# A change to a kernel

A Trainium2 kernel in raw Bass. Each change is traced through the code before it is run; then its result is given, and at the end why.

## The inputs

From the reference program:

~~~python
kernel_name = 'mk_gnn_resnorm_d1_gnn_r32_6c48cc'
~~~

The reference program's inputs, by name, type and shape:

~~~text
x: float32 [3125, 128]
src: int32 [100000]
dst: int32 [100000]
L0_gnn_Wq: float32 [2, 128, 128]
L0_gnn_bq: float32 [2, 128]
L0_gnn_Wk: float32 [2, 128, 128]
L0_gnn_bk: float32 [2, 128]
L0_gnn_Wv: float32 [2, 128, 128]
L0_gnn_bv: float32 [2, 128]
L0_gnn_Wo: float32 [2, 128, 128]
L0_gnn_bo: float32 [2, 128]
L0_gnn_Wpos: float32 [2, 128, 128]
L0_gnn_bpos: float32 [2, 128]
L0_gnn_Wdeg: float32 [2, 1, 128]
L0_gnn_bdeg: float32 [2, 128]
L0_gnn_ln1_g: float32 [2, 128]
L0_gnn_ln1_b: float32 [2, 128]
L0_gnn_ln2_g: float32 [2, 128]
L0_gnn_ln2_b: float32 [2, 128]
L0_gnn_W1: float32 [2, 128, 512]
L0_gnn_b1: float32 [2, 512]
L0_gnn_W2: float32 [2, 512, 128]
L0_gnn_b2: float32 [2, 128]
~~~

## The kernel

This version passes the check below. Parts that the changes do not touch are left out, as marked.

~~~python
import numpy as np
import concourse.bass as bass
from concourse import mybir
from contextlib import ExitStack
F32 = mybir.dt.float32
BF16 = mybir.dt.bfloat16
I32 = mybir.dt.int32
ALU = mybir.AluOpType
ACT = mybir.ActivationFunctionType
AX = mybir.AxisListType
N, E, D, H, L, FF = 3125, 100000, 128, 8, 2, 512
HD = D // H
P = 128
NT = -(-N // P)
NLAST = N - (NT - 1) * P
GC = 8
GE = GC * P
NG = -(-E // GE)
ELAST = E - (NG - 1) * GE
LAST_CHUNKS = -(-ELAST // P)
MW = D + H
SLOTS = 4
UN = 5
NU = NT // UN
FC = FF // P
LO = 64
HI = -(-N // LO)
HB = 28
NHB = NG * GC // HB
FOLD_AT = 3
CLOSING_ACT = 2
RESIDUAL_AT = {2: 3, 4: 2}
EPS = 1e-5
CLIP = 50.0
SCALE = float(HD) ** 0.5
MEAN_DEG = (E + N) / N
TOFF = 32
MAXPAIRS = NG * NT
WORD_BITS = 12
WORD = 1 << WORD_BITS
# ... lines 41 to 43 left out
def gnn_program(nc, x_d, src_d, dst_d, W, out_d):
    ctx = ExitStack()
    with ctx:
        def sb(name, shape, dt=F32):
            return ctx.enter_context(nc.sbuf_tensor(name, shape, dt))
        def sem(name):
            return ctx.enter_context(nc.semaphore(name))
        def spread(ap, axis, n):
            new = ap.unsqueeze(axis)
            shape = list(new.shape)
            shape[axis] = n
            return new.broadcast_to(shape)
        def sems(name, n=L):
            return [sem(f"{name}{i}") for i in range(n)]
        x = sb("x", [P, NT, D])
        qkv = sb("qkv", [P, NT, 3 * D])
        q_parts = sb("q_parts", [P, NT, 3 * D], BF16)
        acc = sb("acc", [P, NT, MW])
        x_first = qkv[:, :, 0:D]
        kv = sb("kv", [P, SLOTS, GC, 2 * D])
        dst_hi = sb("dst_hi", [NG, GE], BF16)
        dst_lo = sb("dst_lo", [NG, GE], BF16)
        dst_col = sb("dst_col", [P, GC, NG])
        src_idx = sb("src_idx", [P, GC, NG], I32)
        idx = sb("idx", [P, SLOTS, GC], I32)
        pair_tab = sb("pair_tab", [1, NG + 2], I32)
        dist = sb("dist", [P, GE], BF16)
        hotT = sb("hotT", [P, 2, GE], BF16)
        hot = sb("hot", [P, 2, GC, P])
        prod = sb("prod", [P, GE])
        dots = sb("dots", [P, GC * H])
        not_nan = sb("not_nan", [P, GC * H])
        clipped = sb("clipped", [P, GC * H])
        att = sb("att", [P, GC * H])
        msg = sb("msg", [P, 2, GC, MW])
        pick = sb("pick", [NG, 2, P], BF16)
        ident = sb("ident", [P, P])
        ones = sb("ones", [P, P])
        zeros = sb("zeros", [P, 512], BF16)
        below = sb("below", [NG, NG])
        node_row = sb("node_row", [P, NT * P])
        neg_node = sb("neg_node", [P, NT])
        is_node = sb("is_node", [P, NT])
        eps_col = sb("eps_col", [P, 1])
        wfold = sb("wfold", [P, L, 3 * D])
# ... lines 89 to 120 left out
        def row_buf(k, dt=F32):
            return kv_flat[0:NG, k * GE:(k + 1) * GE].bitcast(dt) if dt != F32 else kv_flat[0:NG, k * GE:(k + 1) * GE]
        src_i, dst_i, src_f, dst_f, tmp_f = row_buf(0, I32), row_buf(1, I32), row_buf(2), row_buf(3), row_buf(4)
        tmp_i = row_buf(5, I32)
        tmp_j = row_buf(6, I32)
# ... lines 126 to 133 left out
        EC = NG * GC
        def carve(at, a, b):
            return qf[:, at:at + a * b].rearrange("p (a b) -> p a b", b=b)
        hot_lo = [carve(i * LO * HB, LO, HB) for i in range(2)]
        hot_hi = [carve(2 * LO * HB + i * HI * HB, HI, HB) for i in range(2)]
        AT = 2 * (LO + HI) * HB
# ... lines 140 to 145 left out
        src_ci = qkv_flat[:, 2000:2000 + EC].bitcast(I32)
        lo_i = qkv_flat[:, 3000:3000 + EC].bitcast(I32)
        hi_i = qkv_flat[:, 4000:4000 + EC].bitcast(I32)
        self_dots, self_ok, self_clip, self_scores = (
            hot[:, 0, :, :].rearrange("p c n -> p (c n)")[:, k * NT * H:(k + 1) * NT * H] for k in range(4))
        hid = kv_flat[:, 0:UN * FF].rearrange("p (u f) -> p u f", u=UN)
        ps = ctx.enter_context(nc.psum_tensor("ps", [P, 8, 512], F32))
        qd = [ps[:, 2 * b:2 * b + 2, :].rearrange("p b n -> p (b n)") for b in range(2)]
        agg = ps[:, 4:6, 0:MW]
        dst_rows = ps[:, 6:8, :].rearrange("p b n -> p (b n)")
        tp = [ps[:, 5 + u % 3, 0:P] for u in range(UN)]
        wide = [ps[:, u, :] for u in range(UN)]
        cnt = ps[0:LO, 4, 0:HI]
        kv_tab = [nc.dram_tensor(f"kv_tab{l}", [NT * P, 2 * D], F32) for l in range(L)]
        rows_clear = sem("rows_clear")
        consts = sem("consts")
        edges_in = sem("edges_in")
        x_clear = sem("x_clear")
        x_in = sem("x_in")
        raw_in = sems("raw_in")
        kept_in = sems("kept_in")
        chain = sem("chain")
        src_rows = sem("src_rows")
        src_T = sem("src_T")
        dst_T = sem("dst_T")
        cols_read = sem("cols_read")
        hot_ready = sem("hot_ready")
        hot_used = sem("hot_used")
        dst_split = sem("dst_split")
        dst_parts = sem("dst_parts")
        ext_steps = sem("ext_steps")
        ext_ready = sem("ext_ready")
        npair_ready = sem("npair_ready")
        pair_ps = sem("pair_ps")
        tab_ready = sem("tab_ready")
        sq_ready = sem("sq_ready")
        sq_sum = sem("sq_sum")
        deg_sd = sem("deg_sd")
        f_pos = sem("f_pos")
# ... lines 185 to 206 left out
        q_rest = sem("q_rest")
        self_prod = sem("self_prod")
        self_dot = sem("self_dot")
        self_mask = sem("self_mask")
        self_att = sem("self_att")
        self_exp = sem("self_exp")
        self_msg = sem("self_msg")
        idx_ready = sems("idx_ready")
        kv_in = [sems(f"kv_in{l}_", SLOTS) for l in range(L)]
        row_ready = sems("row_ready")
        dist_done = sems("dist_done")
        hotT_ready = sems("hotT_ready")
        hotT_used = sems("hotT_used")
        prod_done = sems("prod_done")
        dot_done = sems("dot_done")
        mask_done = sems("mask_done")
        att_done = sems("att_done")
        exp_done = sems("exp_done")
        msg_done = sems("msg_done")
        gathering = sems("gathering")
        hot_done = sems("hot_done")
        agg_done = sems("agg_done")
        evac_done = sems("evac_done")
        rs_done = sem("rs_done")
        bo_added = sems("bo_added")
        b2_added = sems("b2_added")
        picked = sems("picked")
        ag_done = sems("ag_done")
        agT_ps = sems("agT_ps")
        agT_done = sems("agT_done")
        o_ps = sems("o_ps")
        x2_done = sems("x2_done")
        h_ps = sems("h_ps")
        h_done = sems("h_done")
        y_ps = sems("y_ps")
        y_b = sems("y_b")
# ... lines 243 to 249 left out
        NCONST = 11
        RAW_LOADS = 16
        KEPT_LOADS = 4
        def pair_words(eng, base):
            read = {}
            def word(d):
                if d not in read:
                    w = eng.value_load(pair_tab[0:1, bass.ds(base + d + 2, 1)], min_val=0, max_val=MAXPAIRS * WORD + WORD - 1)
                    least = 0 if isinstance(base, int) and base + d < 0 else 1
                    read[d] = (eng.snap((w >> WORD_BITS).with_bounds(min_val=least, max_val=MAXPAIRS)),
                               eng.snap((w & (WORD - 1)).with_bounds(min_val=1, max_val=MAXPAIRS + TOFF)))
                return read[d]
            return word
        def tile_of(eng, pr, shift):
            return eng.snap((pr + TOFF - shift).with_bounds(min_val=0, max_val=NT - 1))
        def after(eng, semaphore, n):
            if not isinstance(n, int) or n > 0:
                eng.wait_ge(semaphore, n)
        def pipelined(eng, *stages):
            def step(s, v):
                for lag, stage in stages:
                    if not isinstance(s, int) or 0 <= s - lag < NT:
                        stage(s - lag, (v - lag) % UN)
            peeled = 1 + -(-max(lag for lag, _ in stages) // UN)
            for s in range(peeled * UN):
                step(s, s % UN)
            with eng.Fori(peeled, NU) as i:
                for v in range(UN):
                    step(UN * i + v, v)
            for s in range(NT, NT + max(lag for lag, _ in stages)):
                step(s, s % UN)
        def straight(eng, *stages):
            for s in range(NT + max(lag for lag, _ in stages)):
                for lag, stage in stages:
                    if 0 <= s - lag < NT:
                        stage(s - lag, (s - lag) % UN)
        def at(t):
            return bass.ds(t, 1)
        @block.sync
        def _(sp):
            sp.wait_ge(rows_clear, 2)
            for rows, d in ((src_i, src_d), (dst_i, dst_d)):
                sp.dma_start(rows[0:NG - 1, :], d[0:(NG - 1) * GE].rearrange("(g e) -> g e", e=GE)).then_inc(edges_in, 16)
                sp.dma_start(rows[NG - 1:NG, 0:ELAST], d[(NG - 1) * GE:E].rearrange("(g e) -> g e", g=1)).then_inc(edges_in, 16)
            sp.dma_start(x[:, 0:NT - 1, :], x_d[0:(NT - 1) * P, :].rearrange("(t p) d -> p t d", p=P)).then_inc(x_in, 16)
            sp.wait_ge(x_clear, 1)
            sp.dma_start(x[0:NLAST, NT - 1, :], x_d[(NT - 1) * P:N, :]).then_inc(x_in, 16)
            for l in range(L):
                after(sp, f_done, l)
                def load(to, what, done=raw_in):
                    sp.dma_start(to, what).then_inc(done[l], 16)
                load(wpos, W["Wpos"][l])
                for n, k in enumerate(("Wq", "Wk", "Wv")):
                    load(wqkv[:, n * D:(n + 1) * D], W[k][l])
                for n, k in enumerate(("ln1_g", "ln1_b", "ln2_g", "ln2_b", "bpos", "bdeg")):
                    load(vecs[:, l, n:n + 1], W[k][l:l + 1, :].rearrange("a p -> p a"))
                load(vecs[:, l, 6:7], W["Wdeg"][l].rearrange("a p -> p a"))
                for n, k in enumerate(("bq", "bk", "bv")):
                    load(bqkv_row[:, n * D:(n + 1) * D], W[k][l:l + 1, :])
                load(w1, W["W1"][l])
                load(b1_row, W["b1"][l:l + 1, :])
            for l in range(L):
                load(wo[:, l, :], W["Wo"][l], kept_in)
                load(w2[:, l, :, :], W["W2"][l].rearrange("(c p) n -> p c n", p=P), kept_in)
                load(bo_bc[:, l, :], W["bo"][l, :].partition_broadcast(P), kept_in)
                load(b2_bc[:, l, :], W["b2"][l, :].partition_broadcast(P), kept_in)
            for l in range(L):
                table = kv_tab[l][:, :].rearrange("(t p) d -> p t d", p=P)
                with sp.Fori(0, NU) as i:
                    sp.wait_ge(qkv_done[l], UN * i + UN)
                    sp.dma_start(table[:, bass.ds(UN * i, UN), :], qkv[:, bass.ds(UN * i, UN), D:3 * D]).then_inc(tab_out[l], 16)
            sp.wait_ge(self_msg, L * NU)
            sp.wait_ge(q_rest, L * NU)
            sp.wait_ge(tab_out[L - 1], 16 * NU)
            sp.dma_start(x_first[:, 0:NT - 1, :], x_d[0:(NT - 1) * P, :].rearrange("(t p) d -> p t d", p=P)).then_inc(first_in, 16)
            sp.dma_start(x_first[0:NLAST, NT - 1, :], x_d[(NT - 1) * P:N, :]).then_inc(first_in, 16)
            with sp.Fori(0, NU - 1) as i:
                sp.wait_ge(fin_z, i + 1)
                sp.wait_ge(fin_z2, i + 1)
                sp.dma_start(out_d[bass.ds(UN * P * i, UN * P), :].rearrange("(t p) d -> p t d", p=P),
                             x[:, bass.ds(UN * i, UN), :]).then_inc(out_done, 16)
            sp.wait_ge(fin_z, NU)
            sp.wait_ge(fin_z2, NU)
            sp.dma_start(out_d[(NT - UN) * P:(NT - 1) * P, :].rearrange("(t p) d -> p t d", p=P),
                         x[:, NT - UN:NT - 1, :]).then_inc(out_done, 16)
            sp.dma_start(out_d[(NT - 1) * P:N, :], x[0:NLAST, NT - 1, :]).then_inc(out_done, 16)
            sp.wait_ge(out_done, 16 * (NU + 1))
        @block.gpsimd
        def _(pool):
            pool.memset(src_i, -1).then_inc(rows_clear, 1)
            pool.memset(dst_i, -1).then_inc(rows_clear, 1)
            pool.memset(x[:, NT - 1, :], 0.0).then_inc(x_clear, 1)
            pool.memset(ident[:, :], 0.0).then_inc(consts, 1)
            pool.wait_ge(consts, 1)
            pool.affine_select(out=ident[:, :], in_=ident[:, :], compare_op=ALU.not_equal, fill=1.0, base=0,
                               pattern=[[-1, P]], channel_multiplier=1).then_inc(consts, 1)
            pool.iota(lo_ref, pattern=[[1, LO], [0, HB]], base=0, channel_multiplier=0,
                      allow_small_or_imprecise_dtypes=True).then_inc(consts, 1)
            pool.iota(hi_ref, pattern=[[1, HI], [0, HB]], base=0, channel_multiplier=0,
                      allow_small_or_imprecise_dtypes=True).then_inc(consts, 1)
            pool.memset(ones[:, :], 1.0).then_inc(consts, 1)
            pool.memset(is_node[:, :], 1.0).then_inc(consts, 1)
            pool.memset(zeros[:, :], 0.0).then_inc(consts, 1)
            pool.wait_ge(consts, 7)
            pool.affine_select(out=is_node[:, :], in_=is_node[:, :], compare_op=ALU.is_ge, fill=0.0, base=N - 1,
                               pattern=[[-P, NT]], channel_multiplier=-1).then_inc(consts, 1)
            pool.affine_select(out=below[:, :], in_=ones[0:NG, 0:NG], compare_op=ALU.is_ge, fill=0.0, base=-1,
                               pattern=[[1, NG]], channel_multiplier=-1).then_inc(consts, 1)
            pool.iota(neg_node[:, :], pattern=[[-P, NT]], base=0, channel_multiplier=-1,
                      allow_small_or_imprecise_dtypes=True).then_inc(consts, 1)
            pool.iota(node_row[:, :], pattern=[[1, NT * P]], base=0, channel_multiplier=0,
                      allow_small_or_imprecise_dtypes=True).then_inc(consts, 1)
            pool.wait_ge(src_rows, 2)
            nc.gpsimd.tensor_scalar(tmp_f, dst_f, 0.0, float(2 * NT * P), ALU.is_lt, ALU.mult).then_inc(ext_steps, 1)
            pool.wait_ge(ext_steps, 1)
            nc.gpsimd.tensor_tensor(tmp_f, tmp_f, dst_f, ALU.add).then_inc(ext_steps, 1)
            for l in range(L):
                pool.wait_ge(raw_in[l], 16 * RAW_LOADS)
                nc.gpsimd.tensor_tensor(pos1, wpos, ident[:, :], ALU.add).then_inc(f_pos, 1)
            for l in range(L):
                pool.wait_ge(kept_in[l], 16 * KEPT_LOADS)
                with pool.Fori(0, NT) as t:
                    pool.wait_ge(z_done[2 * l], t + 1)
                    nc.gpsimd.tensor_tensor(x[:, at(t), :], x[:, at(t), :], bo_bc[:, l, :].unsqueeze(1), ALU.add).then_inc(bo_added[l], 1)
                pool.wait_ge(tab_out[l], 16 * NU)
                def gather(u, i, g, first=False, chunks=GC):
                    pool.wait_ge(idx_ready[l], g + 1)
                    if not first:
                        pool.wait_ge(msg_done[l], g - SLOTS + 1)
                    pool.sem_inc(gathering[l], 1)
                    for c in range(chunks):
                        pool.indirect_dma_start(kv[:, u, c, :], None, kv_tab[l][:, :],
                                                bass.IndirectOffsetOnAxis(ap=idx[:, u, c:c + 1], axis=0)).then_inc(kv_in[l][u], 16)
                for u in range(SLOTS):
                    gather(u, 0, u, first=True)
                with pool.Fori(1, NG // SLOTS) as i:
                    for u in range(SLOTS):
                        gather(u, i, SLOTS * i + u)
                for u in range(NG % SLOTS):
                    gather(u, NG // SLOTS, NG // SLOTS * SLOTS + u, chunks=LAST_CHUNKS if u == NG % SLOTS - 1 else GC)
                with pool.Fori(0, NT) as t:
                    pool.wait_ge(z_done[2 * l + 1], t + 1)
                    nc.gpsimd.tensor_tensor(x[:, at(t), :], x[:, at(t), :], b2_bc[:, l, :].unsqueeze(1), ALU.add).then_inc(b2_added[l], 1)
        @block.scalar
        def _(act):
            links = [0]
            def link(ins):
                links[0] += 1
                ins.then_inc(act_chain, 1)
                act.wait_ge(act_chain, links[0])
            def stats_sd(k):
                act.wait_ge(mv_done, 3 * k + 3)
                nc.scalar.activation(sd[:, :], var[:, :], ACT.Sqrt, bias=eps_col[:, :]).then_inc(sd_done, 1)
            def normalise(k):
                def stage(t, u):
                    after(act, tp_done[k], t - UN + 1)
                    nc.scalar.activation(z[:, u:u + 1, :], x[:, at(t), :], ACT.Identity,
                                         bias=nmr[:, at(t)], scale=rstd[:, at(t)]).then_inc(z_done[k], 1)
                return stage
            act.wait_ge(dst_split, 1)
            nc.scalar.activation(dst_hi[:, :], tmp_i, ACT.Copy, scale=float(P)).then_inc(dst_parts, 1)
            nc.scalar.activation(dst_lo[:, :], tmp_j, ACT.Copy).then_inc(dst_parts, 1)
            stats_sd(0)
            for l in range(L):
                act.wait_ge(f_posT_ps, l + 1)
                nc.scalar.activation(posT, ps[:, 5, 0:P], ACT.Copy).then_inc(f_posT, 1)
                link(nc.scalar.activation(cvec[:, 0:1], ps[:, 5, P:P + 1], ACT.Identity, bias=vecs[:, l, 4:5]))
                link(nc.scalar.activation(cvec[:, 1:2], cvec[:, 0:1], ACT.Identity, bias=vecs[:, l, 5:6]))
                nc.scalar.activation(c_bc, ones[:, :], ACT.Copy, scale=cvec[:, 1:2])
                nc.scalar.activation(wd_bc, ones[:, :], ACT.Copy, scale=vecs[:, l, 6:7]).then_inc(f_cols, 1)
                act.wait_ge(f_w_ps, l + 1)
                nc.scalar.activation(wfold[:, l, :], ps[:, 6, 0:3 * D], ACT.Copy, scale=vecs[:, l, 0:1]).then_inc(f_w, 1)
                nc.scalar.activation(w1g[:, l, :], w1, ACT.Copy, scale=vecs[:, l, 2:3])
                act.wait_ge(f_b_ps, l + 1)
                nc.scalar.activation(bfold[:, l, :], ps[:, 7, 0:3 * D], ACT.Copy)
                nc.scalar.activation(degw[:, l, :], ps[:, 5, 0:3 * D], ACT.Copy)
                nc.scalar.activation(b1f[:, l, :], ps[:, 6, 0:FC], ACT.Copy).then_inc(f_done, 1)
            act.wait_ge(nmr_done, 1)
            for t in range(UN):
                normalise(0)(t, t)
            act.wait_ge(sq_sum, 1)
            nc.scalar.activation(dcol[:, 1:2], ps[:, 7, 0:1], ACT.Sqrt, scale=1.0 / (N - 1)).then_inc(deg_sd, 1)
            for l in range(L):
                if l:
                    stats_sd(2 * l)
                act.wait_ge(nmr_done, 2 * l + 1)
                def copy_zT(t, u):
                    act.wait_ge(tp_done[2 * l], t + 1)
                    after(act, qkv_ps[l], t - UN + 1)
                    nc.scalar.activation(zT[:, u, :], tp[u], ACT.Copy).then_inc(zT_done[2 * l], 1)
                def normalise_next(t, u):
                    if not (l == 0 and isinstance(t, int) and t < UN):
                        normalise(2 * l)(t, u)
                pipelined(act, (0, normalise_next), (1, copy_zT))
                def pick_rows(g):
                    nc.scalar.activation(pick[:, bass.ds(g % 2, 1), :], spread(ident[0:NG, at(g)], 2, P), ACT.Copy).then_inc(picked[l], 1)
                pick_rows(0)
                pick_rows(1)
                with act.Fori(0, NU) as i:
                    tb = bass.ds(UN * i, UN)
                    act.wait_ge(qkv_done[l], UN * i + UN)
                    nc.scalar.activation(q_parts[:, tb, 0:D], qkv[:, tb, 0:D], ACT.Copy).then_inc(q_part[0], 1)
                with act.Fori(0, NU) as i:
                    tb = bass.ds(UN * i, UN)
                    act.wait_ge(q_rest, l * NU + i + 1)
                    nc.scalar.activation(q_parts[:, tb, D:2 * D], acc[:, tb, 0:D], ACT.Copy).then_inc(q_part[1], 1)
                act.sem_inc(hotT_used[l], 2)
                act.sem_inc(hotT_ready[l], 1)
                if l == 0:
                    act.wait_ge(tab_ready, 1)
                def one_hots(word, d, g):
                    a = word(d - 1)[0]
                    b, shift = word(d)
                    act.wait_ge(row_ready[l], g + 1)
                    pick_rows(g + 2)
                    with act.Fori(a, b) as pr:
                        t = tile_of(act, pr, shift)
                        act.wait_ge(hotT_ready[l], pr + 1)
                        nc.scalar.activation(dist[:, :], dst_rows, ACT.Abs, bias=neg_node[:, at(t)]).then_inc(dist_done[l], 1)
                        act.wait_ge(dist_done[l], pr + 1)
                        act.wait_ge(hotT_used[l], pr + 1)
                        nc.scalar.activation(hotT[:, bass.ds(pr % 2, 1), :], dist[:, :], ACT.Relu, bias=1.0, scale=-1.0).then_inc(hotT_ready[l], 1)
                def weights(u, g):
                    act.wait_ge(att_done[l], g + 1)
                    nc.scalar.activation(msg[:, u % 2, :, D:MW], att[:, :].rearrange("p (c h) -> p c h", h=H), ACT.Exp,
                                         scale=1.0 / SCALE).then_inc(exp_done[l], 1)
                word = pair_words(act, 0)
                one_hots(word, 0, 0)
                act.wait_ge(self_att, l + 1)
                nc.scalar.activation(acc[:, :, D:MW], self_scores.rearrange("p (t h) -> p t h", h=H), ACT.Exp,
                                     scale=1.0 / SCALE).then_inc(self_exp, 1)
                one_hots(word, 1, 1)
                with act.Fori(0, NG // SLOTS) as i:
                    word = pair_words(act, SLOTS * i)
                    for u in range(SLOTS):
                        weights(u, SLOTS * i + u)
                        one_hots(word, u + 2, SLOTS * i + u + 2)
                weights(0, NG - 2)
                weights(1, NG - 1)
                def copy_agT(t, u):
                    act.wait_ge(agT_ps[l], t + 1)
                    after(act, o_ps[l], t - UN + 1)
                    nc.scalar.activation(zT[:, u, :], tp[u], ACT.Copy).then_inc(agT_done[l], 1)
                pipelined(act, (0, copy_agT))
                stats_sd(2 * l + 1)
                act.wait_ge(nmr_done, 2 * l + 1 + 1)
                def gelu(t, u):
                    act.wait_ge(h_ps[l], t + 1)
                    after(act, y_ps[l], t - UN + 1)
                    for c in range(FC):
                        last = nc.scalar.activation(hid[:, u, c * P:(c + 1) * P], wide[u][:, c * P:(c + 1) * P], ACT.Gelu,
                                                    bias=b1f[:, l, c:c + 1])
                    last.then_inc(h_done[l], 1)
                pipelined(act, (0, normalise(2 * l + 1)), (2, gelu))
            stats_sd(2 * L)
            act.wait_ge(nmr_done, 2 * L + 1)
            with act.Fori(0, NU) as i:
                for u in range(CLOSING_ACT):
                    t = at(UN * i + u)
                    last = nc.scalar.activation(x[:, t, :], x[:, t, :], ACT.Identity, bias=nmr[:, t], scale=rstd[:, t])
                last.then_inc(fin_z, 1)
        @block.vector
        def _(dve):
            links = [0]
            def link(ins):
                links[0] += 1
                ins.then_inc(chain, 1)
                dve.wait_ge(chain, links[0])
            def tile_stats(k, t):
                nc.vector.bn_stats(stats[:, at(t), :], x[:, at(t), :]).then_inc(st_done[k], 1)
            def variance(k):
                dve.wait_ge(st_done[k], NT)
                nc.vector.tensor_tensor(half_gap[:, :], stats[:, :, 1], stats[:, :, 4], ALU.subtract)
                nc.vector.tensor_tensor(mean2[:, :], stats[:, :, 1], stats[:, :, 4], ALU.add)
                nc.vector.tensor_tensor(sq_dev[:, :], stats[:, :, 2], stats[:, :, 5], ALU.add).then_inc(mv_done, 1)
                dve.wait_ge(mv_done, 3 * k + 1)
                nc.vector.scalar_tensor_tensor(out=gap2[:, :], in0=half_gap[:, :], scalar=0.25, in1=half_gap[:, :],
                                               op0=ALU.mult, op1=ALU.mult).then_inc(mv_done, 1)
                dve.wait_ge(mv_done, 3 * k + 2)
                nc.vector.scalar_tensor_tensor(out=var[:, :], in0=sq_dev[:, :], scalar=1.0 / D, in1=gap2[:, :],
                                               op0=ALU.mult, op1=ALU.add).then_inc(mv_done, 1)
            def scales(k):
                dve.wait_ge(sd_done, k + 1)
                nc.vector.reciprocal(rstd[:, :], sd[:, :]).then_inc(rstd_done, 1)
                dve.wait_ge(rstd_done, k + 1)
                nc.vector.scalar_tensor_tensor(out=nmr[:, :], in0=mean2[:, :], scalar=-0.5, in1=rstd[:, :],
                                               op0=ALU.mult, op1=ALU.mult).then_inc(nmr_done, 1)
            dve.sem_inc(self_dot, 1)
            link(nc.vector.memset(eps_col[:, :], EPS))
            link(nc.vector.memset(dev[:, :], 0.0))
            dve.wait_ge(edges_in, 64)
            nc.vector.tensor_copy(src_f, src_i).then_inc(src_rows, 1)
            nc.vector.tensor_copy(dst_f, dst_i).then_inc(src_rows, 1)
            nc.vector.tensor_single_scalar(tmp_i, dst_i, 7, ALU.arith_shift_right)
            nc.vector.tensor_single_scalar(tmp_j, dst_i, P - 1, ALU.bitwise_and).then_inc(dst_split, 1)
            dve.wait_ge(x_in, 32)
            for t in range(NT):
                tile_stats(0, t)
            variance(0)
            def cols(bank):
                return ps[:, bank:bank + 2, 0:4 * NG]
            dve.wait_ge(src_T, 1)
            link(nc.vector.tensor_copy(src_ci.rearrange("p (b n) -> p b n", b=2), cols(0)))
            link(nc.vector.tensor_single_scalar(lo_i, src_ci, LO - 1, ALU.bitwise_and))
# ... lines 554 to 557 left out
            dve.wait_ge(ext_steps, 2)
            nc.vector.tensor_reduce(ext[:, 0:1], tmp_f, AX.X, ALU.min).then_inc(ext_ready, 1)
            dve.wait_ge(ext_ready, 1)
            link(nc.vector.tensor_copy(ext_i[:, :], ext[:, :]))
# ... lines 562 to 566 left out
            nc.vector.tensor_copy(dst_col[:, :, :].rearrange("p (b c) g -> p b (c g)", b=2), cols(2)).then_inc(cols_read, 1)
            nc.vector.tensor_scalar(src_idx[:, :, :].rearrange("p (b c) g -> p b (c g)", b=2), cols(0), 0.0, None, ALU.max).then_inc(cols_read, 1)
            dve.wait_ge(pair_ps, 1)
            first_ps, count_ps, tile_ps = (ps[0:1, 7, 128 * k:128 * k + NG] for k in (1, 2, 3))
# ... lines 571 to 580 left out
            with dve.Fori(0, NHB // 2) as i:
                for b in range(2):
                    k = 2 * i + b
                    dve.wait_ge(hot_used, k + 1)
                    nc.vector.tensor_tensor(hot_lo[b], lo_ref, spread(src_lo[:, bass.ds(k * HB, HB)], 1, LO), ALU.is_equal)
                    nc.vector.tensor_tensor(hot_hi[b], hi_ref, spread(src_hi[:, bass.ds(k * HB, HB)], 1, HI), ALU.is_equal).then_inc(hot_ready, 1)
            dve.wait_ge(hot_used, NHB + 2)
            dve.wait_ge(consts, NCONST)
# ... lines 589 to 599 left out
            for l in range(L):
# ... lines 601 to 603 left out
                def fetch_idx(u, g):
                    nc.vector.tensor_copy(idx[:, u, :], src_idx[:, :, bass.ds(g, 1)].rearrange("p c o -> p (c o)")).then_inc(idx_ready[l], 1)
                if l == 0:
                    dve.wait_ge(cols_read, 2)
# ... lines 608 to 611 left out
                def add_products(t, u):
                    dve.wait_ge(qkv_ps[l], t + 1)
                    nc.vector.tensor_tensor(qkv[:, at(t), :], qkv[:, at(t), :], wide[u][:, 0:3 * D].unsqueeze(1), ALU.add).then_inc(qkv_done[l], 1)
                def degree_and_bias(t):
                    nc.vector.scalar_tensor_tensor(out=qkv[:, at(t), :], in0=degw[:, l + 1, :].unsqueeze(1), scalar=degn[:, at(t)],
                                                   in1=bfold[:, l + 1, :].unsqueeze(1), op0=ALU.mult, op1=ALU.add).then_inc(qkv_ahead, 1)
                def add_degree(t, u):
                    dve.wait_ge(qkv_ps[l], t + 1)
                    nc.vector.scalar_tensor_tensor(out=qkv[:, at(t), :], in0=degw[:, l, :].unsqueeze(1), scalar=degn[:, at(t)],
                                                   in1=wide[u][:, 0:3 * D].unsqueeze(1), op0=ALU.mult, op1=ALU.add).then_inc(qkv_deg, 1)
                def add_bias(t, u):
                    dve.wait_ge(qkv_deg, t + 1)
                    nc.vector.tensor_tensor(qkv[:, at(t), :], qkv[:, at(t), :], bfold[:, l, :].unsqueeze(1), ALU.add).then_inc(qkv_done[l], 1)
# ... lines 625 to 629 left out
                def blocks():
                    return dve.Fori(0, NU)
                def rest(tb):
                    return acc[:, tb, 0:D]
# ... lines 634 to 662 left out
                def evacuate(end, shift):
                    t = tile_of(dve, end - 1, shift)
                    dve.wait_ge(agg_done[l], end)
                    dve.wait_ge(evac_done[l], end + 1)
                    nc.vector.tensor_tensor(acc[:, at(t), :], acc[:, at(t), :],
                                            agg[:, bass.ds((end + 1) % 2, 1), :], ALU.add).then_inc(evac_done[l], 1)
                def one_hot(u, g, t):
                    nc.vector.tensor_tensor(hot[:, u % 2, :, :], spread(node_row[:, bass.ds(t * P, P)], 1, GC),
                                            dst_col[:, :, at(g)].broadcast_to([P, GC, P]), ALU.is_equal).then_inc(hot_done[l], 1)
                def further_tiles(u, g, a, b, shift):
                    with dve.If(b > a + 1):
                        with dve.Fori(a + 1, b) as pr:
                            dve.wait_ge(agg_done[l], pr)
                            one_hot(u, g, tile_of(dve, pr, shift))
                            evacuate(pr, shift)
# ... lines 678 to 729 left out
                def quotient(t, u):
                    if u == 0:
                        tb = bass.ds(t, UN)
                        nc.vector.tensor_tensor(ag[:, tb, :].rearrange("p t (h d) -> p t h d", d=HD),
                                                acc[:, tb, 0:D].rearrange("p t (h d) -> p t h d", d=HD),
                                                spread(rsum[:, tb, :], 3, HD), ALU.mult).then_inc(ag_done[l], UN)
                def residual(t, u):
                    if u in RESIDUAL_AT:
                        n = RESIDUAL_AT[u]
                        tb = bass.ds(t - n + 1, n)
                        dve.wait_ge(o_ps[l], t + 1)
                        nc.vector.tensor_tensor(x[:, tb, :], x[:, tb, :], ps[:, u - n + 1:u + 1, 0:D], ALU.add).then_inc(x2_done[l], n)
                        dve.wait_ge(x2_done[l], t + 1)
                        for k in range(n):
                            tile_stats(2 * l + 1, t - n + 1 + k)
# ... lines 745 to 747 left out
                def copy_zT(t, u):
                    dve.wait_ge(tp_done[2 * l + 1], t + 1)
                    after(dve, h_ps[l], t - UN + 1)
                    nc.vector.tensor_copy(zT[:, u, :], tp[u]).then_inc(zT_done[2 * l + 1], 1)
                def residual_2(t, u):
                    dve.wait_ge(b2_added[l], t + 1)
                    dve.wait_ge(y_ps[l], t + 1)
                    nc.vector.tensor_tensor(x[:, at(t), :], x[:, at(t), :], wide[u][:, 0:D].unsqueeze(1), ALU.add).then_inc(x3_done[l], 1)
                def residual_first(t, u):
                    dve.wait_ge(x3_done[l], t + 1)
                    nc.vector.tensor_tensor(x[:, at(t), :], x[:, at(t), :], x_first[:, at(t), :], ALU.add).then_inc(fin_add, 1)
                def stats_3(t, u):
                    if l == L - 1:
                        dve.wait_ge(fin_add, t + 1)
                    else:
                        dve.wait_ge(x3_done[l], t + 1)
                    tile_stats(2 * l + 2, t)
# ... lines 765 to 778 left out
        def _(pe):
            MM = nc.tensor.matmul
# ... lines 781 to 783 left out
            for which, bank, done in ((src_f, 0, src_T), (dst_f, 2, dst_T)):
                for c in range(GC):
                    last = nc.tensor.transpose(ps[:, bank + c // 4, (c % 4) * NG:(c % 4 + 1) * NG], which[:, c * P:(c + 1) * P], ident[0:NG, 0:NG])
                last.then_inc(done, 1)
            def count(i):
                for b in range(2):
                    pe.wait_ge(hot_ready, 2 * i + b + 1)
                    for c in range(HB):
                        last = MM(cnt, hot_lo[b][:, :, c], hot_hi[b][:, :, c], start=False, stop=True, skip_group_check=True)
                    last.then_inc(hot_used, 1)
            pe.wait_ge(consts, NCONST)
            pe.wait_ge(npair_ready, 1)
            MM(ps[0:1, 7, 128:128 + NG], npair[:, :], below[:, :], start=True, stop=True)
            MM(ps[0:1, 7, 256:256 + NG], npair[:, :], ident[0:NG, 0:NG], start=True, stop=True)
            MM(ps[0:1, 7, 384:384 + NG], tiles[:, 0:1], ident[0:NG, 0:NG], start=True, stop=True).then_inc(pair_ps, 1)
            def fold_transpose(l):
                pe.wait_ge(f_pos, l + 1)
                after(pe, f_done, l)
                nc.tensor.transpose(ps[:, 5, 0:P], pos1, ident[:, :])
                MM(ps[:, 5, P:P + 1], pos1, vecs[:, l, 1:2], start=True, stop=True).then_inc(f_posT_ps, 1)
            def fold_weights(l):
                pe.wait_ge(f_posT, l + 1)
                MM(ps[:, 6, 0:3 * D], posT, wqkv, start=True, stop=True).then_inc(f_w_ps, 1)
            def fold_biases(l):
                pe.wait_ge(f_cols, l + 1)
                pe.wait_ge(tab_ready, 1)
                MM(ps[:, 7, 0:3 * D], c_bc, wqkv, start=True, stop=False)
                MM(ps[:, 7, 0:3 * D], ones[0:1, :], bqkv_row, start=False, stop=True)
                MM(ps[:, 5, 0:3 * D], wd_bc, wqkv, start=True, stop=True)
                pe.wait_ge(f_w, l + 1)
                for c in range(FC):
                    MM(ps[:, 6, c:c + 1], w1[:, c * P:(c + 1) * P], vecs[:, l, 3:4], start=True, stop=False)
                    last = MM(ps[:, 6, c:c + 1], b1_row[:, c * P:(c + 1) * P], ones[0:1, 0:1], start=False, stop=True)
                last.then_inc(f_b_ps, 1)
            pe.wait_ge(consts, 7)
            MM(cnt, zeros[:, 0:LO], zeros[:, 0:HI], start=True, stop=False, skip_group_check=True)
# ... lines 820 to 829 left out
            pe.wait_ge(f_done, L)
            MM(ps[:, 7, 0:1], ones[:, :], dcol[:, 0:1], start=True, stop=True).then_inc(sq_sum, 1)
            for l in range(L):
                def transposed(k):
                    def stage(t, u):
                        pe.wait_ge(z_done[k], t + 1)
                        after(pe, zT_done[k], t - 1)
                        nc.tensor.transpose(tp[u], z[:, u, :], ident[:, :]).then_inc(tp_done[k], 1)
                    return stage
                def project_qkv(t, u):
                    pe.wait_ge(zT_done[2 * l], t + 1)
                    after(pe, qkv_done[l] if l else qkv_deg, t - UN + 1)
                    MM(wide[u][:, 0:3 * D], zT[:, u, :], wfold[:, l, :], start=True, stop=True).then_inc(qkv_ps[l], 1)
                if l == 0:
                    pe.wait_ge(cols_read, 2)
                    pe.wait_ge(deg_sd, 1)
                pipelined(pe, (0, transposed(2 * l)), (1, project_qkv))
                if l == 0:
                    pe.wait_ge(dst_parts, 2)
                pe.wait_ge(qkv_done[l], NT)
                def broadcast_rows(gp, g, a):
                    pe.wait_ge(picked[l], g + 1)
                    if a is not None:
                        pe.wait_ge(dist_done[l], a)
                    for half in range(2):
                        cut = slice(512 * half, 512 * half + 512)
                        for part, start in ((dst_hi, True), (dst_lo, False)):
                            last = MM(dst_rows[:, cut], pick[:, gp, :], part[:, cut], start=start, stop=not start)
                    last.then_inc(row_ready[l], 1)
                def gather_q(u, g, a, b, shift):
                    if not (isinstance(g, int) and g < 2):
                        pe.wait_ge(prod_done[l], g - 1)
                    def gather_pair(pr, first):
                        t = tile_of(pe, pr, shift)
                        pe.wait_ge(hotT_ready[l], pr + 2)
                        for c in range(GC):
                            for k in range(3):
                                last = MM(qd[u % 2][:, c * P:(c + 1) * P], hotT[:, bass.ds(pr % 2, 1), c * P:(c + 1) * P],
                                          q_parts[:, at(t), k * D:(k + 1) * D], start=first and c % 4 == 0 and k == 0,
                                          stop=True, skip_group_check=True)
                        last.then_inc(hotT_used[l], 1)
                    gather_pair(a, True)
                    with pe.If(b > a + 1):
                        with pe.Fori(a + 1, b) as pr:
                            gather_pair(pr, False)
                def sum_pair(u, pr):
                    pe.wait_ge(hot_done[l], pr + 1)
                    pe.wait_ge(evac_done[l], pr + 1)
                    for c in range(GC):
                        last = MM(agg[:, bass.ds(pr % 2, 1), :], hot[:, u % 2, c, :], msg[:, u % 2, c, :], start=(c == 0), stop=(c == GC - 1))
                    last.then_inc(agg_done[l], 1)
                def sum_further(u, a, b):
                    with pe.If(b > a + 1):
                        with pe.Fori(a + 1, b) as pr:
                            sum_pair(u, pr)
                def pe_group(u, g, word, d, more=True, ahead=True):
                    if more:
                        gather_q(u + 1, g + 1, word(d)[0], *word(d + 1))
                    if ahead:
                        broadcast_rows(u % 2, g + 2, word(d + 1)[0])
                    if not (isinstance(g, int) and g == 0):
                        sum_further(u + 1, word(d - 2)[0], word(d - 1)[0])
                    pe.wait_ge(msg_done[l], g + 1)
                    sum_pair(u, word(d - 1)[0])
                word = pair_words(pe, 0)
                broadcast_rows(0, 0, None)
                pe.wait_ge(q_part[2], l * NU + NU)
                gather_q(0, 0, word(-1)[0], *word(0))
                broadcast_rows(1, 1, word(0)[0])
                for g in range(SLOTS):
                    pe_group(g, g, word, g)
                with pe.Fori(1, NG // SLOTS) as i:
                    word = pair_words(pe, SLOTS * i)
                    for u in range(SLOTS):
                        pe_group(u, SLOTS * i + u, word, u)
                word = pair_words(pe, 0)
                pe_group(0, NG - 2, word, NG - 2, ahead=False)
                pe_group(1, NG - 1, word, NG - 1, more=False, ahead=False)
                sum_further(1, word(NG - 2)[0], word(NG - 1)[0])
                def transpose_ag(t, u):
                    pe.wait_ge(ag_done[l], t + 1)
                    after(pe, agT_done[l], t - 1)
                    nc.tensor.transpose(tp[u], ag[:, t, :], ident[:, :]).then_inc(agT_ps[l], 1)
                def project_out(t, u):
                    pe.wait_ge(agT_done[l], t + 1)
                    after(pe, x2_done[l], t - UN + 1)
                    MM(wide[u][:, 0:D], zT[:, u, :], wo[:, l, :], start=True, stop=True).then_inc(o_ps[l], 1)
                straight(pe, (0, transpose_ag), (1, project_out))
                def hidden(t, u):
                    pe.wait_ge(zT_done[2 * l + 1], t + 1)
                    after(pe, x3_done[l], t - UN + 1)
                    for c in range(FC):
                        last = MM(wide[u][:, c * P:(c + 1) * P], w1g[:, l, c * P:(c + 1) * P], zT[:, u, :], start=True, stop=True)
                    last.then_inc(h_ps[l], 1)
                def project_ffn(t, u):
                    pe.wait_ge(h_done[l], t + 1)
                    for c in range(FC):
                        last = MM(wide[u][:, 0:D], hid[:, u, c * P:(c + 1) * P], w2[:, l, c, :], start=(c == 0), stop=(c == FC - 1))
                    last.then_inc(y_ps[l], 1)
                pipelined(pe, (0, transposed(2 * l + 1)), (1, hidden), (3, project_ffn))
_WEIGHTS = ["Wq", "bq", "Wk", "bk", "Wv", "bv", "Wo", "bo", "Wpos", "bpos", "Wdeg", "bdeg",
            "ln1_g", "ln1_b", "ln2_g", "ln2_b", "W1", "b1", "W2", "b2"]
def kernel(**inputs):
# ... lines 933 to 938 left out
    def given(name):
        a = _np.ascontiguousarray(inputs[name])
        arrays[f"in_{name}"] = a
        return nc.dram_tensor(f"in_{name}", a.shape, _mybir.dt.from_np(a.dtype), kind="ExternalInput").ap()
    x, src, dst = given("x"), given("src"), given("dst")
    weights = {k: given(f"L0_gnn_{k}") for k in _WEIGHTS}
    out = nc.dram_tensor("out_0", (N, D), _mybir.dt.float32, kind="ExternalOutput").ap()
# ... lines 946 to 949 left out
~~~

## The check

Each version is built for the chip and then run in the instruction-level simulator with its race detector on. The run must end, and the outputs must be finite and agree with the reference within bounds. A version can fail by a data race, a semaphore race, a deadlock, NaN or inf, wrong values, a read of memory that it has not written, or a refusal by the build. The simulator fills memory that was never written with NaN and refuses most reads of bytes that still belong to an earlier tile.

## Change 1, to the kernel above

~~~diff
--- before.py
+++ after.py
@@ -20,6 +20,8 @@
 LAST_CHUNKS = -(-ELAST // P)
 MW = D + H
 SLOTS = 4
+ROWS = 3
+TURN = 2 * ROWS
 UN = 5
 NU = NT // UN
 FC = FF // P
@@ -61,8 +63,7 @@
         acc = sb("acc", [P, NT, MW])
         x_first = qkv[:, :, 0:D]
         kv = sb("kv", [P, SLOTS, GC, 2 * D])
-        dst_hi = sb("dst_hi", [NG, GE], BF16)
-        dst_lo = sb("dst_lo", [NG, GE], BF16)
+        dst_rows = sb("dst_rows", [P, ROWS, GE], I32)
         dst_col = sb("dst_col", [P, GC, NG])
         src_idx = sb("src_idx", [P, GC, NG], I32)
         idx = sb("idx", [P, SLOTS, GC], I32)
@@ -76,7 +77,6 @@
         clipped = sb("clipped", [P, GC * H])
         att = sb("att", [P, GC * H])
         msg = sb("msg", [P, 2, GC, MW])
-        pick = sb("pick", [NG, 2, P], BF16)
         ident = sb("ident", [P, P])
         ones = sb("ones", [P, P])
         zeros = sb("zeros", [P, 512], BF16)
@@ -152,7 +152,6 @@
         ps = ctx.enter_context(nc.psum_tensor("ps", [P, 8, 512], F32))
         qd = [ps[:, 2 * b:2 * b + 2, :].rearrange("p b n -> p (b n)") for b in range(2)]
         agg = ps[:, 4:6, 0:MW]
-        dst_rows = ps[:, 6:8, :].rearrange("p b n -> p (b n)")
         tp = [ps[:, 5 + u % 3, 0:P] for u in range(UN)]
         wide = [ps[:, u, :] for u in range(UN)]
         cnt = ps[0:LO, 4, 0:HI]
@@ -171,8 +170,7 @@
         cols_read = sem("cols_read")
         hot_ready = sem("hot_ready")
         hot_used = sem("hot_used")
-        dst_split = sem("dst_split")
-        dst_parts = sem("dst_parts")
+        rows_in = [sems(f"rows_in{l}_", ROWS) for l in range(L)]
         ext_steps = sem("ext_steps")
         ext_ready = sem("ext_ready")
         npair_ready = sem("npair_ready")
@@ -213,7 +211,6 @@
         self_msg = sem("self_msg")
         idx_ready = sems("idx_ready")
         kv_in = [sems(f"kv_in{l}_", SLOTS) for l in range(L)]
-        row_ready = sems("row_ready")
         dist_done = sems("dist_done")
         hotT_ready = sems("hotT_ready")
         hotT_used = sems("hotT_used")
@@ -230,7 +227,6 @@
         rs_done = sem("rs_done")
         bo_added = sems("bo_added")
         b2_added = sems("b2_added")
-        picked = sems("picked")
         ag_done = sems("ag_done")
         agT_ps = sems("agT_ps")
         agT_done = sems("agT_done")
@@ -313,11 +309,20 @@
                 load(w2[:, l, :, :], W["W2"][l].rearrange("(c p) n -> p c n", p=P), kept_in)
                 load(bo_bc[:, l, :], W["bo"][l, :].partition_broadcast(P), kept_in)
                 load(b2_bc[:, l, :], W["b2"][l, :].partition_broadcast(P), kept_in)
+            sp.wait_ge(rows_clear, 3)
             for l in range(L):
                 table = kv_tab[l][:, :].rearrange("(t p) d -> p t d", p=P)
                 with sp.Fori(0, NU) as i:
                     sp.wait_ge(qkv_done[l], UN * i + UN)
                     sp.dma_start(table[:, bass.ds(UN * i, UN), :], qkv[:, bass.ds(UN * i, UN), D:3 * D]).then_inc(tab_out[l], 16)
+                for g in range(NG):
+                    r = g % ROWS
+                    if g >= ROWS:
+                        sp.wait_ge(exp_done[l], max(1, g - ROWS))
+                    elif l:
+                        sp.wait_ge(exp_done[l - 1], NG)
+                    n = min(GE, E - g * GE)
+                    sp.dma_start(dst_rows[:, r, 0:n], dst_d[g * GE:g * GE + n].partition_broadcast(P)).then_inc(rows_in[l][r], 16)
             sp.wait_ge(self_msg, L * NU)
             sp.wait_ge(q_rest, L * NU)
             sp.wait_ge(tab_out[L - 1], 16 * NU)
@@ -338,6 +343,7 @@
         def _(pool):
             pool.memset(src_i, -1).then_inc(rows_clear, 1)
             pool.memset(dst_i, -1).then_inc(rows_clear, 1)
+            pool.memset(dst_rows[:, :, :], -1).then_inc(rows_clear, 1)
             pool.memset(x[:, NT - 1, :], 0.0).then_inc(x_clear, 1)
             pool.memset(ident[:, :], 0.0).then_inc(consts, 1)
             pool.wait_ge(consts, 1)
@@ -406,9 +412,6 @@
                     nc.scalar.activation(z[:, u:u + 1, :], x[:, at(t), :], ACT.Identity,
                                          bias=nmr[:, at(t)], scale=rstd[:, at(t)]).then_inc(z_done[k], 1)
                 return stage
-            act.wait_ge(dst_split, 1)
-            nc.scalar.activation(dst_hi[:, :], tmp_i, ACT.Copy, scale=float(P)).then_inc(dst_parts, 1)
-            nc.scalar.activation(dst_lo[:, :], tmp_j, ACT.Copy).then_inc(dst_parts, 1)
             stats_sd(0)
             for l in range(L):
                 act.wait_ge(f_posT_ps, l + 1)
@@ -441,10 +444,6 @@
                     if not (l == 0 and isinstance(t, int) and t < UN):
                         normalise(2 * l)(t, u)
                 pipelined(act, (0, normalise_next), (1, copy_zT))
-                def pick_rows(g):
-                    nc.scalar.activation(pick[:, bass.ds(g % 2, 1), :], spread(ident[0:NG, at(g)], 2, P), ACT.Copy).then_inc(picked[l], 1)
-                pick_rows(0)
-                pick_rows(1)
                 with act.Fori(0, NU) as i:
                     tb = bass.ds(UN * i, UN)
                     act.wait_ge(qkv_done[l], UN * i + UN)
@@ -457,15 +456,14 @@
                 act.sem_inc(hotT_ready[l], 1)
                 if l == 0:
                     act.wait_ge(tab_ready, 1)
-                def one_hots(word, d, g):
+                def one_hots(word, d, r, n):
                     a = word(d - 1)[0]
                     b, shift = word(d)
-                    act.wait_ge(row_ready[l], g + 1)
-                    pick_rows(g + 2)
+                    act.wait_ge(rows_in[l][r], 16 * (n + 1))
                     with act.Fori(a, b) as pr:
                         t = tile_of(act, pr, shift)
                         act.wait_ge(hotT_ready[l], pr + 1)
-                        nc.scalar.activation(dist[:, :], dst_rows, ACT.Abs, bias=neg_node[:, at(t)]).then_inc(dist_done[l], 1)
+                        nc.scalar.activation(dist[:, :], dst_rows[:, r, :], ACT.Abs, bias=neg_node[:, at(t)]).then_inc(dist_done[l], 1)
                         act.wait_ge(dist_done[l], pr + 1)
                         act.wait_ge(hotT_used[l], pr + 1)
                         nc.scalar.activation(hotT[:, bass.ds(pr % 2, 1), :], dist[:, :], ACT.Relu, bias=1.0, scale=-1.0).then_inc(hotT_ready[l], 1)
@@ -474,18 +472,22 @@
                     nc.scalar.activation(msg[:, u % 2, :, D:MW], att[:, :].rearrange("p (c h) -> p c h", h=H), ACT.Exp,
                                          scale=1.0 / SCALE).then_inc(exp_done[l], 1)
                 word = pair_words(act, 0)
-                one_hots(word, 0, 0)
+                one_hots(word, 0, 0, 0)
                 act.wait_ge(self_att, l + 1)
                 nc.scalar.activation(acc[:, :, D:MW], self_scores.rearrange("p (t h) -> p t h", h=H), ACT.Exp,
                                      scale=1.0 / SCALE).then_inc(self_exp, 1)
-                one_hots(word, 1, 1)
-                with act.Fori(0, NG // SLOTS) as i:
-                    word = pair_words(act, SLOTS * i)
-                    for u in range(SLOTS):
-                        weights(u, SLOTS * i + u)
-                        one_hots(word, u + 2, SLOTS * i + u + 2)
-                weights(0, NG - 2)
-                weights(1, NG - 1)
+                one_hots(word, 1, 1, 0)
+                with act.Fori(0, NG // TURN) as i:
+                    word = pair_words(act, TURN * i)
+                    for u in range(TURN):
+                        g = TURN * i + u
+                        weights(u, g)
+                        one_hots(word, u + 2, (u + 2) % ROWS, TURN // ROWS * i + (u + 2) // ROWS)
+                word = pair_words(act, 0)
+                for g in range(NG // TURN * TURN, NG):
+                    weights(g, g)
+                    if g + 2 < NG:
+                        one_hots(word, g + 2, (g + 2) % ROWS, (g + 2) // ROWS)
                 def copy_agT(t, u):
                     act.wait_ge(agT_ps[l], t + 1)
                     after(act, o_ps[l], t - UN + 1)
@@ -540,8 +542,6 @@
             dve.wait_ge(edges_in, 64)
             nc.vector.tensor_copy(src_f, src_i).then_inc(src_rows, 1)
             nc.vector.tensor_copy(dst_f, dst_i).then_inc(src_rows, 1)
-            nc.vector.tensor_single_scalar(tmp_i, dst_i, 7, ALU.arith_shift_right)
-            nc.vector.tensor_single_scalar(tmp_j, dst_i, P - 1, ALU.bitwise_and).then_inc(dst_split, 1)
             dve.wait_ge(x_in, 32)
             for t in range(NT):
                 tile_stats(0, t)
@@ -844,18 +844,7 @@
                     pe.wait_ge(cols_read, 2)
                     pe.wait_ge(deg_sd, 1)
                 pipelined(pe, (0, transposed(2 * l)), (1, project_qkv))
-                if l == 0:
-                    pe.wait_ge(dst_parts, 2)
                 pe.wait_ge(qkv_done[l], NT)
-                def broadcast_rows(gp, g, a):
-                    pe.wait_ge(picked[l], g + 1)
-                    if a is not None:
-                        pe.wait_ge(dist_done[l], a)
-                    for half in range(2):
-                        cut = slice(512 * half, 512 * half + 512)
-                        for part, start in ((dst_hi, True), (dst_lo, False)):
-                            last = MM(dst_rows[:, cut], pick[:, gp, :], part[:, cut], start=start, stop=not start)
-                    last.then_inc(row_ready[l], 1)
                 def gather_q(u, g, a, b, shift):
                     if not (isinstance(g, int) and g < 2):
                         pe.wait_ge(prod_done[l], g - 1)
@@ -882,20 +871,16 @@
                     with pe.If(b > a + 1):
                         with pe.Fori(a + 1, b) as pr:
                             sum_pair(u, pr)
-                def pe_group(u, g, word, d, more=True, ahead=True):
+                def pe_group(u, g, word, d, more=True):
                     if more:
                         gather_q(u + 1, g + 1, word(d)[0], *word(d + 1))
-                    if ahead:
-                        broadcast_rows(u % 2, g + 2, word(d + 1)[0])
                     if not (isinstance(g, int) and g == 0):
                         sum_further(u + 1, word(d - 2)[0], word(d - 1)[0])
                     pe.wait_ge(msg_done[l], g + 1)
                     sum_pair(u, word(d - 1)[0])
                 word = pair_words(pe, 0)
-                broadcast_rows(0, 0, None)
                 pe.wait_ge(q_part[2], l * NU + NU)
                 gather_q(0, 0, word(-1)[0], *word(0))
-                broadcast_rows(1, 1, word(0)[0])
                 for g in range(SLOTS):
                     pe_group(g, g, word, g)
                 with pe.Fori(1, NG // SLOTS) as i:
@@ -903,8 +888,8 @@
                     for u in range(SLOTS):
                         pe_group(u, SLOTS * i + u, word, u)
                 word = pair_words(pe, 0)
-                pe_group(0, NG - 2, word, NG - 2, ahead=False)
-                pe_group(1, NG - 1, word, NG - 1, more=False, ahead=False)
+                pe_group(0, NG - 2, word, NG - 2)
+                pe_group(1, NG - 1, word, NG - 1, more=False)
                 sum_further(1, word(NG - 2)[0], word(NG - 1)[0])
                 def transpose_ag(t, u):
                     pe.wait_ge(ag_done[l], t + 1)
~~~

### Trace

1. The diff, in order.
- Constants: `ROWS = 3`, `TURN = 6`.
- SBUF: `dst_hi`, `dst_lo` and `pick` go; `dst_rows` becomes an SBUF tensor `[P, 3, 1024]` I32.
- PSUM: the view of banks 6 and 7 under the name `dst_rows` goes.
- Semaphores: `dst_split`, `dst_parts`, `row_ready` (2) and `picked` (2) go; `rows_in` (2 x 3) comes.
- SP: `wait_ge(rows_clear, 3)`, then 98 broadcast loads per layer after the table stores.
- Pool: a third memset increments `rows_clear`.
- ACT: the split copies and `pick_rows` go; `one_hots` takes a slot and load number; the group loop turns by 6 with a Python tail.
- DVE: the two integer splits go.
- PE: `broadcast_rows` and its waits go.

2. Sizes. NT = 25 and NG = 98. ELAST = 100000 - 97*1024 = 672, and LAST_CHUNKS = 6. Removed SBUF per partition is 2048 + 2048 + 512 = 4608 B; added is 3*1024*4 = 12288 B. Growth is 7680 B. The declarations include left-out lines 89 to 120, so the total cannot be formed. Printed tensors come to about 175 KB before the change, and the weights and buffers visible only by use (`w1g`, `w2`, `bfold`, `degw`, `z`, `zT`, `stats`) add perhaps 24 KB. Against about 208 KiB usable this appears to fit, but it stays a residual risk. Semaphores go down by 6 and up by 6.

3. Are the loads legal? `dst_d[g * GE:g * GE + n].partition_broadcast(P)` gives `[128, n]`, matching `dst_rows[:, r, 0:n]`. No dtype changes, since `dst_i` (I32) was already filled from the same tensor on SP. The source repeats; the destination names each element once. For g = 97, n = min(1024, 672) = 672, so the source ends at 100000 = E. In bounds.

4. Is the ACT operand legal? `nc.scalar.activation(dist[:, :], dst_rows[:, r, :], ACT.Abs, bias=neg_node[:, at(t)])` reads I32 from SBUF, shape `[P, 1024]`. The removed lines read I32 `tmp_i` by ACT in the same way. Values up to 3124 are exact in fp32. A distance of 0 stays 0 and one of at least 1 stays at least 1 in bf16, so the Relu yields the same one-hot.

5. The first fill. Pool memsets `src_i`, `dst_i`, then `dst_rows`, each incrementing `rows_clear`. Could SP's early `wait_ge(rows_clear, 2)` be met by increments 1 and 3? Each Q7 core works its share in order, and an instruction completes only when all eight are done, so the third cannot complete before the second. SP later waits for 3 before its first write of `dst_rows`, so memset and DMA are ordered.

6. Slot reuse. Load g overwrites the slot of group g-3, waiting for `exp_done[l] >= max(1, g - ROWS)`. ACT's order is one_hots(0), self exp, one_hots(1), weights(0), one_hots(2), weights(1), one_hots(3), and so on; weights(k) brings `exp_done` to k+1.
- g = 3: needs one_hots(0) finished; value 1 comes from weights(0), later.
- g = 4: needs one_hots(1); value 1 again follows it.
- g = 5: needs one_hots(2); value 2 comes from weights(1), after it.
- g = 50: needs one_hots(47); value 47 comes from weights(46), after it.
- g = 97: needs one_hots(94); value 94 comes from weights(93), after it.

Is the read complete, not merely issued? Each dist is followed by `act.wait_ge(dist_done[l], pr + 1)`, so completion is observed before the exp. For l = 1 and g < 3 the wait is `exp_done[0] >= 98`, after every one_hots of layer 0. No overwrite race.

7. Semaphore counts. Can two loads on one `rows_in[l][r]` be in flight? Load g+3 waits for an `exp_done` that follows one_hots(g), which itself waited `16 * (n + 1)` for load g. At most one is in flight, and its increments follow the previous wait. That avoids the shared-semaphore hazard described in the Trainium skill's DMA page.

8. The load number in the loop. The target is g+2 = 6i+u+2. The slot is (u+2)%3 and the load is 2i+(u+2)//3.
- i = 0, u = 0: group 2, slot 2, load 0.
- i = 0, u = 1: group 3, slot 0, load 1.
- i = 8, u = 3: group 53, slot 2, load 17, and 53//3 = 17.
- i = 15, u = 5: group 97, slot 1, load 32, and 97//3 = 32.

The tail has g = 96 and 97, calling `weights` only. Parity `u % 2` equals g%2 because TURN is even. Groups 0 and 1 are done before the loop with n = 0. All 98 are covered once.

9. Pair words. The loop reads word(1) to word(7); the largest index is 90+7+2 = 99, and `pair_tab` has 100 entries. Register pressure: seven words read per turn on ACT against five before. PE's loop already reads word(-2) to word(4), also seven, so the count has a precedent.

10. Padding in the last group. Earlier, columns 672 to 1023 came from -1 values. Now load 97 leaves slot 1's tail holding group 94's destinations. Can they reach the output? They may set ones in `hotT`, so `qd` holds real q rows for padding edges rather than zero. The aggregation uses `hot`, compared with `dst_col`, which comes from `dst_f` and still has -1 there; its rows are zero. The kv for these edges is either gathered from index 0 or stale and finite, and the score buffers are named for a clip with CLIP = 50, so exp stays finite. Zero times finite adds zero. The edge_group code is left out; no need for zero q is shown. The stale bytes were written and waited for, so the read is of defined data.

11. SP order and deadlock. Layer 0: table stores, then rows. Gathers wait for `tab_out[0]`, all issued before the rows. Row g waits only on exps of groups up to g-4 (or 0), whose one_hots need rows already issued; g = 3 needs weights(0), which needs rows 0 and 1, loaded freely. Table stores of layer 1 wait behind load 97, which needs `exp_done[0] >= 94`, reached without layer 1. `first_in` is now issued later but is needed only by `residual_first` after the last attention phase. No cycle.

12. Waits that went with the removed blocks.
- ACT's `row_ready` and PE's `dist_done` guarded the PSUM rows, and PE's `picked` guarded `pick`; both are now gone.
- `dst_parts` guarded `dst_hi`/`dst_lo`, gone.
- `dst_split` guarded `tmp_i`/`tmp_j`; printed lines no longer write them.

Did any order other reuse? `gather_q` writes banks 0 to 3 after `qkv_done[l] >= 25`. `agg` bank 5 aliases `tp[0]`; PE saw every `zT_done` in `project_qkv`, so ACT's reads are finished. In `transpose_ag`, banks 5 to 7 are written after `ag_done`, which follows evacuation; ACT no longer reads banks 6 and 7 in the edge phase. Pool gathers overwrite the `dst_i` rows in `kv` long after DVE's `src_rows` copies and the PE transposes, with `tab_out` in between.

13. Weighing. The riskiest new access is SP's overwrite of a row slot still read by ACT; `sp.wait_ge(exp_done[l], max(1, g - ROWS))` closes it together with the `dist_done` wait. The stale tail of the last group is masked by `hot`. What remains is SBUF space in unprinted declarations and a hidden user of a removed name. The forecast is a pass.

Verdict before the run: it passes the check (chance of passing: 86 in 100).

### Result

The version passed the check.

## Why change 1 passed

A near version failed with a data race:

~~~text
RaceCondition: Single-core race (core 0)
WRITE(dst_rows) without proper synchronization with prior op WRITE(dst_rows) that updates rows_in0_0 to 16, but this WRITE only waited on rows_in0_0 >= 0. Both are SDMA packets (numbered per (queue, engine) ring, over the whole run, in the order their producers registered them): prior is packets on HWDGE queue of SP (qSPDynamicHW) engines 0,1,2,3,4,5,6,7,8,9,10,11,12,13,14,15 (#51 on engine 0); current is packets on HWDGE queue of SP (qSPDynamicHW) engines 0,1,2,3,4,5,6,7,8,9,10,11,12,13,14,15 (#54 on engine 0): same ring (engine 0), but no packet from #51 up to (not including) #54 carries DMB [cut]
[cut]
~~~

From that version to this one:

~~~diff
--- before.py
+++ after.py
@@ -319,5 +319,5 @@
                     r = g % ROWS
                     if g >= ROWS:
-                        sp.wait_ge(exp_done[l], g - ROWS)
+                        sp.wait_ge(exp_done[l], max(1, g - ROWS))
                     elif l:
                         sp.wait_ge(exp_done[l - 1], NG)
~~~

The new access most easily broken is the refill of a `dst_rows` slot. `r = g % ROWS` sends loads 0 and 3 of a layer to slot 0. The line that keeps them apart is `sp.wait_ge(exp_done[l], max(1, g - ROWS))`. For g = 3 it waits for 1, which only `weights(0, ...)` supplies. ACT issues that after `one_hots(word, 0, 0, 0)`, which waited for `rows_in` to reach 16 and for each `dist_done`. So load 0 has landed and been read.

The near version had `g - ROWS`, which is 0 at g = 3, and a wait for 0 holds nothing. Its message fits: two writes of `dst_rows`, the earlier one raising `rows_in0_0` to 16, the later having waited only for `>= 0`, packets #51 and #54 on one SP queue. That the pair is loads 0 and 3 is likely; the message gives no group, though the semaphore name gives layer 0, slot 0.

From g = 4 on, both forms give the same value, and value g - 3 comes from weights(g - 4), which follows one_hots(g - 3).

The deciding rule comes from the message, and the Trainium skill's DMA page agrees: two DMA writes of the same bytes on one queue are not ordered, so a completion must be waited for. The near version on a chip: not run.

The trace in hindsight. The forecast was right. Step 6 decided it: at g = 3 "value 1 comes from weights(0), later", and likewise at g = 4, 5, 50 and 97. Step 7 closed the shared semaphore. Recounted: growth 7680 B, load 32 in slot 1 for group 97, last pair index 99 of 100 entries, seven words read per turn. Step 2 rested on an estimate over left-out declarations, step 10 on the left-out edge_group code, and step 12 on printed lines alone for `tmp_i` and `tmp_j`. The result settles that the build found space and registers, that the I32 operand was accepted, that no hidden user of a removed name stopped it, and that the stale tail of the last group did no harm within the check's bounds.

To carry over. When a ring of DMA-filled slots is guarded by a progress count minus the ring size, evaluate the wait at the first reuse of a slot: a threshold of 0 orders nothing, and a shared DMA queue does not order the two writes either.
